# A change to a kernel

A Trainium2 kernel in Tile for eight cores. Each change is traced through the code before it is run; then its result is given, and at the end why.

## The kernel

This version passes the check below.

~~~python
import math
import concourse.bass as bass
import concourse.tile as tile
from concourse import mybir
ACT = mybir.ActivationFunctionType
OP = mybir.AluOpType
AX = mybir.AxisListType
F32 = mybir.dt.float32
F16 = mybir.dt.float16
BF = mybir.dt.bfloat16
E = mybir.EngineType
U32 = mybir.dt.uint32
I32 = mybir.dt.int32
SHARD = ("core_a", "core_b", "hbm")
MAGIC = 12582912.0
TWO_PI = 6.283185
T = 128
C = 112
def input_shard_spec():
    return {
        "x": (SHARD, None, None),
        "ctx_768": (SHARD, None, None),
        "L0_ffn_W1": (SHARD, None, None),
        "L0_ffn_b1": (SHARD, None),
        "L0_ffn_W2": (SHARD, None, None),
    }
def bcast(ap, parts):
    return ap.unsqueeze(0).broadcast_to([parts] + list(ap.shape))
def kernel(tc: tile.TileContext, ins: dict, outs: list) -> None:
    nc = tc.nc
    V, S, G, PE, SY = nc.vector, nc.scalar, nc.gpsimd, nc.tensor, nc.sync
    ins = {k: v[tuple(slice(None) for _ in v.shape)] for k, v in ins.items()}
    A = {k[8:]: v for k, v in ins.items() if k.startswith("L0_attn_")}
    X = {k[9:]: v for k, v in ins.items() if k.startswith("L0_xattn_")}
    Fn = {k[7:]: v for k, v in ins.items() if k.startswith("L0_ffn_")}
    x_in, ctx_in, out = ins["x"], ins["ctx_768"], outs[0][:, :, :]
    groups = [list(range(8))]
    with (
        tc.tile_pool(name="sb", bufs=1) as sb,
        tc.tile_pool(name="ps", bufs=1, space=bass.MemoryType.PSUM) as ps,
        tc.manual_schedule(engines={E.PE, E.Activation, E.DVE, E.SP}),
    ):
        def st(shape, dt, name):
            return sb.tile(shape, dt, name=name)
        psum = ps.tile([128, 8, 512], F32, name="psum")
        def pt(bank, shape, dt=F32):
            v = psum[0:shape[0], bank]
            v = v.bitcast(BF) if dt == BF else v
            v = v[:, 0:math.prod(shape[1:])]
            if len(shape) == 3:
                v = v.rearrange("p (a b) -> p a b", a=shape[1])
            if len(shape) == 4:
                v = v.rearrange("p (a b c) -> p a b c", a=shape[1], b=shape[2])
            return v
        x_bf = st([56, 2, 128], BF, "x_bf")
        SY.dma_start(out=x_bf[:], in_=x_in.rearrange("b l d -> l b d"))
        cw = st([4, 288], BF, "cw")
        S.dma_start(out=cw[:], in_=A["conv_w"].rearrange("j o c -> j (o c)"))
        S.preload_act_table_set("natural_log_exp_and_others")
        w_in = st([128, 288], BF, "w_in")
        SY.dma_start(out=w_in[:], in_=A["in_proj_w"])
        sl = st([T, 32], BF, "sl")
        SY.dma_start(out=sl[:, 0:28], in_=bcast(A["decay_slopes"], T))
        SY.dma_start(out=sl[:, 28:32], in_=bcast(A["anchor_slopes"], T))
        ssc = st([T, 32], BF, "ssc")
        SY.dma_start(out=ssc[:], in_=bcast(A["score_scale"], T))
        dl = st([T, 3], BF, "dl")
        SY.dma_start(out=dl[:], in_=bcast(A["deriv_logits"], T))
        th = st([T, 512], BF, "th")
        SY.dma_start(out=th[:], in_=bcast(A["theta"].flatten(), T))
        wq = st([128, 128], BF, "wq")
        SY.dma_start(out=wq[:], in_=X["Wq"])
        wk = st([96, 128], BF, "wk")
        SY.dma_start(out=wk[:], in_=X["Wk"])
        wo = st([128, 128], BF, "wo")
        SY.dma_start(out=wo[:], in_=A["out_proj_w"])
        w1 = st([128, 4, 128], BF, "w1")
        SY.dma_start(out=w1[:], in_=Fn["W1"].rearrange("e (p c) d -> p (e c) d", c=4))
        b1 = st([128, 4], BF, "b1")
        SY.dma_start(out=b1[:], in_=Fn["b1"].rearrange("e (p c) -> p (e c)", c=4))
        ctr = st([125, 2, 12, 96], BF, "ctr")
        SY.dma_start(out=ctr[:].rearrange("p b c d -> p b (c d)"), in_=ctx_in.rearrange("b (p c) d -> p b (c d)", c=12))
        w2 = st([128, 512], BF, "w2")
        SY.dma_start(out=w2[:], in_=Fn["W2"].rearrange("e d f -> d (e f)"))
        bq = st([128, 1], BF, "bq")
        SY.dma_start(out=bq[:], in_=X["bq"].unsqueeze(1))
        wv = st([96, 128], BF, "wv")
        SY.dma_start(out=wv[:], in_=X["Wv"])
        bvb = st([T, 128], BF, "bvb")
        SY.dma_start(out=bvb[:], in_=bcast(X["bv"], T))
        wr = st([8, 128], BF, "wr")
        SY.dma_start(out=wr[:], in_=Fn["Wr"])
        br = st([T, 8], BF, "br")
        SY.dma_start(out=br[:], in_=bcast(Fn["br"], T))
        b2 = st([8, 128], BF, "b2")
        SY.dma_start(out=b2[:], in_=Fn["b2"])
        gam = st([T, 128], BF, "gam")
        SY.dma_start(out=gam[:], in_=bcast(Fn["gamma"], T))
        bet = st([T, 128], BF, "bet")
        SY.dma_start(out=bet[:], in_=bcast(Fn["beta"], T))
        pool_order = tc.manual_schedule(engines={E.Pool})
        pool_order.__enter__()
        wz = st([128, 128], BF, "wz")
        V.memset(wz[:], 0.0)
        p_warm = pt(7, [128, 128])
        def warm(n):
            for _ in range(n):
                PE.matmul(p_warm[:], wz[:], wz[:], start=True, stop=True)
        idb = st([128, 128], BF, "idb")
        V.memset(idb[:], 1.0)
        G.affine_select(out=idb[:], in_=idb[:], pattern=[[1, 128]], compare_op=OP.is_equal,
                        fill=0.0, base=0, channel_multiplier=-1)
        par = st([T, 1], I32, "par")
        G.iota(par[:], pattern=[[0, 1]], base=0, channel_multiplier=1)
        cb = st([1, 288], BF, "cb")
        G.dma_start(out=cb[:], in_=A["conv_b"].unsqueeze(0))
        wri = st([4, 2, 16], BF, "wri")
        for r, k in enumerate(("W_re", "W_im")):
            G.dma_start(out=wri[:, r], in_=A[k].rearrange("(h m) o -> h (m o)", h=4))
        nsb = st([4, 2, 4], BF, "nsb")
        G.dma_start(out=nsb[:], in_=A["norm_scale"].rearrange("(r h m) -> h r m", r=2, h=4))
        xT = st([128, 128], BF, "xT")
        V.memset(xT[:], 0.0)
        zx, zg, zs = st([128, 131], BF, "zx"), st([128, 131], BF, "zg"), st([32, 131], BF, "zs")
        for z in (zx, zg, zs):
            V.memset(z[:, 0:3], 0.0)
        yg = st([128, T], BF, "yg")
        V.memset(yg[:], 0.0)
        ones = st([1, 128], BF, "ones")
        V.memset(ones[:], 1.0)
        epst = st([128, 1], F32, "epst")
        V.memset(epst[:], 1e-5)
        hpi = st([T, 1], F32, "hpi")
        V.memset(hpi[:], math.pi / 2)
        lnb = st([128, 1], F32, "lnb")
        V.memset(lnb[:], -10.0 * math.log(2.0))
        r2c = st([T, 128], BF, "r2c")
        tri = st([T, T], BF, "tri")
        V.memset(tri[:], 1.0)
        blk = st([128, 32, 4], BF, "blk")
        V.memset(blk[:], 1.0)
        pos0 = st([T, 1], I32, "pos0")
        V.tensor_scalar(pos0[:], par[:], 63, None, OP.bitwise_and)
        npos = st([T, 32], F32, "npos")
        V.tensor_scalar(npos[:, 0:28], pos0[:].broadcast_to([T, 28]), 55.0, -55.0, OP.min, OP.add)
        V.tensor_scalar(npos[:, 28:32], pos0[:].broadcast_to([T, 4]), 55.0, -1.0, OP.min, OP.mult)
        sel = st([4, 32, 4], BF, "sel")
        V.tensor_scalar(sel[:], idb[0:4, 0:4].unsqueeze(1).broadcast_to([4, 32, 4]), -1.0, None, OP.mult)
        cen = st([128, 128], BF, "cen")
        V.tensor_scalar(cen[:], idb[:], -1.0 / 128, None, OP.add)
        idf = st([128, 128], F32, "idf")
        V.tensor_copy(idf[:], idb[:])
        G.affine_select(out=tri[:], in_=tri[:], pattern=[[1, T]], compare_op=OP.is_ge,
                        fill=0.0, base=0, channel_multiplier=-1)
        G.memset(tri[0:64, 64:128], 0.0)
        cwT = st([128, 3, 4], F32, "cwT")
        dg = st([128, 4, 128], BF, "dg")
        wns4 = st([4, 8, 4], BF, "wns4")
        def pool_dg():
            G.tensor_tensor(dg[:], idb[:].unsqueeze(1).broadcast_to([128, 4, 128]), cwT[:, 1].unsqueeze(2).broadcast_to([128, 4, 128]), OP.mult)
        def pool_wns4():
            G.tensor_tensor(wns4[:], wri[:].rearrange("p r (m o) -> p (r m) o", o=4),
                            nsb[:].rearrange("p r m -> p (r m)").unsqueeze(2).broadcast_to([4, 8, 4]), OP.mult)
        def pool_blk():
            G.affine_select(out=blk[:], in_=blk[:], pattern=[[-4, 32], [0, 4]], compare_op=OP.is_ge,
                            fill=0.0, base=0, channel_multiplier=1)
            G.affine_select(out=blk[:], in_=blk[:], pattern=[[4, 32], [0, 4]], compare_op=OP.is_ge,
                            fill=0.0, base=3, channel_multiplier=-1)
        p_wn = pt(4, [128, 32], F32)
        wns = st([128, 8, 4], BF, "wns")
        bd = st([128, 8, 32, 4], BF, "bd")
        wn_mm = lambda: PE.matmul(p_wn[:], sel[:].rearrange("p k h -> p (k h)"), wns4[:].rearrange("p r o -> p (r o)"), start=True, stop=True)
        wn_cp = lambda: V.tensor_copy(wns[:].rearrange("p r o -> p (r o)"), p_wn[:])
        def pool_bd(r):
            G.tensor_tensor(bd[:, 4 * r:4 * r + 4], blk[:].unsqueeze(1).broadcast_to([128, 4, 32, 4]),
                            wns[:, 4 * r:4 * r + 4].unsqueeze(2).broadcast_to([128, 4, 32, 4]), OP.mult)
        w1m = st([128, 4, 128], BF, "w1m")
        def make_w1m():
            G.tensor_tensor(w1m[:, :, 0:127], w1[:, :, 0:127], w1[:, :, 127:128].broadcast_to([128, 4, 127]), OP.subtract)
            G.tensor_copy(w1m[:, :, 127], b1[:])
        bqx = st([128, 128], BF, "bqx")
        iot = st([T, 8], F32, "iot")
        warm(6)
        p_xT = pt(0, [128, 2, 64], BF)
        for b in range(2):
            PE.transpose(p_xT[:, b, 0:56], x_bf[:, b], idb[0:56, 0:56])
        p_cw = pt(3, [128, 3, 4], BF)
        for n in (2, 0, 1):
            c = min(128, 288 - 128 * n)
            PE.transpose(p_cw[0:c, n], cw[:, 128 * n:128 * n + c], idb[0:4, 0:4])
        V.tensor_copy(xT[:].rearrange("d (b l) -> d b l", b=2)[:, :, 0:56], p_xT[:, :, 0:56])
        V.tensor_copy(cwT[0:32, 2], p_cw[0:32, 2])
        V.tensor_copy(cwT[:, 0:2], p_cw[:, 0:2])
        ds = st([32, 4, 32], BF, "ds")
        V.tensor_tensor(ds[:], idb[0:32, 0:32].unsqueeze(1).broadcast_to([32, 4, 32]), cwT[0:32, 2].unsqueeze(2).broadcast_to([32, 4, 32]), OP.mult)
        dx = st([128, 4, 128], BF, "dx")
        for j in range(4):
            V.tensor_scalar(dx[:, j], idb[:], cwT[:, 0, j:j + 1], None, OP.mult)
        pool_dg()
        xTv = xT[:]
        p_zs, p_zx, p_zg = pt(4, [32, T]), pt(0, [128, T]), pt(6, [128, T])
        PE.matmul(p_zs[:], w_in[:, 256:288], xTv, start=True, stop=True)
        PE.matmul(p_zx[:], w_in[:, 0:128], xTv, start=True, stop=True)
        PE.matmul(p_zg[:], w_in[:, 128:256], xTv, start=True, stop=True)
        S.copy(zs[:, 3:131], p_zs[:])
        S.copy(zx[:, 3:131], p_zx[:])
        na = st([T, 32], F32, "na")
        S.activation(na[:], sl[:], ACT.Abs)
        sp = st([T, 32], F32, "sp")
        V.scalar_tensor_tensor(sp[:], sl[:], 0.0, npos[:], OP.max, OP.mult)
        p_sr = pt(5, [T, 32], F32)
        p_x = pt(1, [T, 128], F32)
        p_g = pt(2, [128, 2, 56])
        for j in range(4):
            PE.matmul(p_sr[:], zs[:, j:j + T], ds[:, j], start=j == 0, stop=False)
        PE.matmul(p_sr[:], ones[:], cb[:, 256:288], start=False, stop=True)
        PE.matmul(p_x[:], ones[:], cb[:, 0:128], start=True, stop=False)
        for j in range(4):
            PE.matmul(p_x[:], zx[:, j:j + T], dx[:, j], start=False, stop=j == 3)
        warm(8)
        spe = st([T, 32], F32, "spe")
        S.activation(spe[:], na[:], ACT.Exp, scale=-1.0)
        spl = st([T, 32], F32, "spl")
        S.activation(spl[:], spe[:], ACT.Ln, bias=1.0)
        S.copy(zg[:, 3:131], p_zg[:])
        s1 = st([T, 32], F32, "s1")
        V.tensor_tensor(s1[:], p_sr[:], ssc[:], OP.mult)
        s2 = st([T, 32], F32, "s2")
        V.tensor_scalar(s2[:], s1[:], 20.0, -20.0, OP.min, OP.max)
        dmx = st([T, 1], F32, "dmx")
        V.tensor_reduce(dmx[:], dl[:], AX.X, OP.max, negate=True)
        dec = st([T, 32], F32, "dec")
        V.tensor_tensor(dec[:], spl[:], npos[:], OP.mult)
        s3 = st([T, 32], F32, "s3")
        V.tensor_tensor(s3[:], s2[:], sp[:], OP.add)
        arg = st([T, 32], F32, "arg")
        V.tensor_tensor(arg[:], dec[:], s3[:], OP.add)
        de = st([T, 3], F32, "de")
        dsum = st([T, 1], F32, "dsum")
        S.activation(de[:], dl[:], ACT.Exp, bias=dmx[:], accum_out=dsum[:])
        pwx = st([T, 32, 4], BF, "pwx")
        S.activation(pwx[:], arg[:].unsqueeze(2).broadcast_to([T, 32, 4]), ACT.Exp)
        S.preload_act_table_set("silu_and_others")
        ph = st([T, 4, 128], F32, "ph")
        rr = st([T, 4, 128], F32, "rr")
        uu = st([T, 4, 128], F16, "uu")
        ua = st([T, 4, 128], F16, "ua")
        sc = st([T, 2, 2, 2, 128], BF, "sc")
        rem = st([T, 2, 4, 128], BF, "rem")
        thv = th[:].rearrange("t (k m) -> t m k", m=4)
        hsl = [slice(0, 2), slice(2, 4)]
        i16 = mybir.dt.int16
        xv = st([T, 128], F32, "xv")
        V.tensor_copy(xv[:], p_x[:])
        for hs in hsl:
            V.scalar_tensor_tensor(ph[:, hs], xv[:].unsqueeze(1).broadcast_to([T, 2, 128]), 1.0 / (2 * math.pi), thv[:, hs], OP.mult, OP.mult)
        for hs in hsl:
            V.tensor_scalar(rr[:, hs], ph[:, hs], MAGIC, MAGIC, OP.add, OP.subtract)
        pl = st([T, 3, 128], F32, "pl")
        pp = st([T, 128], BF, "pp")
        G.tensor_scalar(pl[:, 0], xv[:], de[:, 2:3], de[:, 1:2], OP.mult, OP.subtract)
        G.tensor_tensor(pl[:, 1], pl[:, 0], xv[:], OP.mult)
        pool_wns4()
        G.tensor_scalar(pl[:, 2], pl[:, 1], de[:, 0:1], None, OP.subtract)
        G.tensor_tensor(pp[:], pl[:, 2], pwx[:].rearrange("t k h -> t (k h)"), OP.mult)
        pool_blk()
        for hs in hsl:
            V.tensor_tensor(uu[:, hs], ph[:, hs], rr[:, hs], OP.subtract)
            V.tensor_scalar(ua[:, hs].bitcast(i16), uu[:, hs].bitcast(i16), 0x7FFF, None, OP.bitwise_and)
        for h, hs in enumerate(hsl):
            S.activation(sc[:, h, 1], uu[:, hs], ACT.Sin, scale=TWO_PI)
            S.activation(sc[:, h, 0], ua[:, hs], ACT.Sin, scale=-TWO_PI, bias=hpi[:])
        scl = 1.0 / math.sqrt(128.0)
        tri3 = tri[:].rearrange("p (b l) -> p b l", b=2)[:, :, 0:56]
        p_den = pt(3, [128, 2, 56])
        PE.matmul(p_den, pwx[:].rearrange("t k h -> t (k h)"), tri3, start=True, stop=True)
        p_den = pt(3, [128, C])
        warm(3)
        for j in range(4):
            PE.matmul(p_g, dg[:, j], zg[:, j:j + T].rearrange("p (b l) -> p b l", b=2)[:, :, 0:56], start=j == 0, stop=False)
        PE.matmul(p_g, cb[:, 128:256], ones[:].rearrange("p (b l) -> p b l", b=2)[:, :, 0:56], start=False, stop=True)
        p_g = pt(2, [128, C])
        ctxT = st([96, 2, 12, 125], BF, "ctxT")
        def ctx_tr(i):
            p = pt((5, 6, 4)[i], [96, 2, 4, 128], BF)
            for b in range(2):
                for c in range(4):
                    PE.transpose(p[:, b, c, 0:125], ctr[:, b, 4 * i + c], idb[0:125, 0:125])
            return p
        p_w3 = pt(6, [128, 3, 128], F32)
        PE.matmul(p_w3[:, 0], wq[:], cen[:], start=True, stop=True)
        PE.matmul(p_w3[:, 1], wo[:], idb[:], start=True, stop=True)
        PE.matmul(p_w3[:, 2, 0:96], wk[:], idb[0:96, 0:96], start=True, stop=True)
        wn_mm()
        warm(13)
        wn_cp()
        pool_bd(0)
        pool_bd(1)
        G.tensor_copy(bqx[:], bq[:].broadcast_to([128, 128]))
        make_w1m()
        wrc = st([8, 128], F32, "wrc")
        wrm = st([8, 2], F32, "wrm")
        wrT = st([128, 8], F32, "wrT")
        G.iota(iot[:], pattern=[[1, 8]], base=0, channel_multiplier=0, allow_small_or_imprecise_dtypes=True)
        gt = st([128, C], F32, "gt")
        S.activation(gt[:], p_g[:], ACT.Silu)
        S.preload_act_table_set("natural_log_exp_and_others")
        dn = st([128, C], F32, "dn")
        V.tensor_scalar(dn[:], p_den[:], 1e-4, dsum[:], OP.max, OP.mult)
        dn3 = st([128, C], F32, "dn3")
        V.scalar_tensor_tensor(dn3[:], dn[:], 32e-5, dn[:], OP.mult, OP.mult)
        for h in range(2):
            V.tensor_tensor(rem[:, h], sc[:, h].rearrange("t r m k -> t (r m) k"), pp[:].unsqueeze(1).broadcast_to([T, 4, 128]), OP.mult)
        num = st([128, 2, 4, C], BF, "num")
        sq = st([128, 2, 4, C], BF, "sq")
        p_n = []
        for h in range(2):
            p = pt(h, [128, 4, C])
            for m in range(4):
                PE.matmul(p[:, m].rearrange("p (b l) -> p b l", b=2), rem[:, h, m], tri3, start=True, stop=True)
            p_n.append(p)
        V.tensor_copy(num[:, 0], p_n[0][:])
        S.activation(sq[:, 1], p_n[1][:], ACT.Square)
        V.tensor_tensor(sq[:, 0], num[:, 0], num[:, 0], OP.mult)
        V.tensor_copy(num[:, 1], p_n[1][:])
        w3 = st([128, 3, 128], BF, "w3")
        wqT, woT, wkT = w3[:, 0], w3[:, 1], w3[:, 2, 0:96]
        S.copy(w3[:].rearrange("p a b -> p (a b)")[:, 0:352], p_w3[:].rearrange("p a b -> p (a b)")[:, 0:352])
        wrj = st([8, 128], F32, "wrj")
        S.activation(wrj[:], wr[:], ACT.Copy, accum_out=wrm[:, 0:1])
        G.tensor_scalar(wrm[:, 1:2], wrm[:, 0:1], -1.0 / 128, None, OP.mult)
        G.tensor_scalar(wrc[:], wr[:], wrm[:, 1:2], None, OP.add)
        pool_order.__exit__(None, None, None)
        p_t0 = ctx_tr(0)
        p_y = pt(2, [128, C])
        p_ms = pt(3, [128, C])
        blkf = blk[:].rearrange("p k o -> p (k o)")
        def y_mm(h):
            for n, (r, m) in enumerate([(0, 0), (0, 1), (1, 0), (1, 1)]):
                PE.matmul(p_y[:], bd[:, 4 * r + 2 * h + m].rearrange("p k o -> p (k o)"), num[:, h, 2 * r + m],
                          start=h == 0 and n == 0, stop=h == 1 and n == 3)
        PE.matmul(p_ms[:], idf[:], dn3[:], start=True, stop=False)
        for n in range(4):
            PE.matmul(p_ms[:], blkf, sq[:, 0, n], start=False, stop=False)
        for n in range(4):
            PE.matmul(p_ms[:], blkf, sq[:, 1, n], start=False, stop=n == 3)
        p_a = pt(4, [128, 96], F32)
        PE.matmul(p_a[:], wqT, wkT, start=True, stop=True)
        wa = st([128, 96], BF, "wa")
        y_mm(0)
        y_mm(1)
        wsh = st([128, 8, 128], BF, "wsh")
        wall = st([128, 8, 8, 128], BF, "wall")
        cwo = st([128, 2, 96], BF, "cwo")
        lv = st([128, C], F32, "lv")
        S.activation(lv[:], p_ms[:], ACT.Ln, scale=2.0 ** -25)
        S.copy(wa[:], p_a[:])
        gr = st([128, C], F32, "gr")
        S.activation(gr[:], lv[:], ACT.Exp, scale=-0.5, bias=lnb[:])
        p_b = pt(4, [128, 2, 96], F32)
        PE.matmul(p_b[:, 0], woT, wa[:], start=True, stop=True)
        PE.matmul(p_b[:, 1], bqx[:], wkT, start=True, stop=True)
        S.copy(cwo[:], p_b[:])
        S.copy(ctxT[:, :, 0:4], p_t0[:, :, :, 0:125])
        yg0 = st([128, C], F32, "yg0")
        V.tensor_tensor(yg0[:], p_y[:], gt[:], OP.mult)
        yg3 = lambda v: v.rearrange("p (b l) -> p b l", b=2)
        V.tensor_tensor(yg3(yg[:])[:, :, 0:56], yg3(yg0[:]), yg3(gr[:]), OP.mult)
        p_o = pt(0, [T, 128], F32)
        PE.matmul(p_o[:], xTv, idb[:], start=True, stop=False)
        p_q = pt(1, [96, T], F32)
        PE.matmul(p_q[:], wa[:], xTv, start=True, stop=False)
        p_t1 = ctx_tr(1)
        PE.matmul(p_o[:], yg[:], wo[:], start=False, stop=True)
        PE.matmul(p_q[:], cwo[:, 0], yg[:], start=False, stop=False)
        p_t2 = ctx_tr(2)
        p_w = pt(5, [128, 8, 128], BF)
        for c in range(4):
            PE.transpose(p_w[:, c], w1m[:, c], idb[:])
            PE.transpose(p_w[:, 4 + c], w2[:, c::4], idb[:])
        cnt = [0]
        def stats(src, eps=epst[:]):
            i = cnt[0] = cnt[0] + 1
            bs = st([T, 6], F32, f"bs{i}")
            V.bn_stats(bs[:], src)
            mv = st([T, 2], F32, f"mv{i}")
            V.bn_aggr(mv[:], bs[:])
            l = st([T, 1], F32, f"ll{i}")
            S.activation(l[:], mv[:, 1:2], ACT.Ln, bias=eps)
            return mv, l
        def rstd(l):
            rs = st([T, 1], F32, f"rs{cnt[0]}")
            S.activation(rs[:], l[:], ACT.Exp, scale=-0.5)
            return rs
        mv1, l1 = stats(p_o[:])
        V.tensor_copy(ctxT[:, :, 4:8], p_t1[:, :, :, 0:125])
        sd1 = st([T, 1], F32, "sd1")
        S.activation(sd1[:], l1[:], ACT.Exp, scale=0.5)
        rs1 = rstd(l1)
        zc = st([T, 96], BF, "zc")
        V.tensor_scalar(zc[:], cwo[:, 1], sd1[:], None, OP.mult)
        PE.matmul(p_q[:], zc[:], idb[:], start=False, stop=True)
        p_wr = pt(6, [128, 8], F32)
        PE.transpose(p_wr[:], wrc[:], idf[0:8, 0:8])
        S.copy(ctxT[:, :, 8:12], p_t2[:, :, :, 0:125])
        qk = st([96, T], BF, "qk")
        V.tensor_scalar(qk[:], p_q[:], scl, None, OP.mult)
        V.tensor_copy(wrT[:], p_wr[:])
        S.copy(wsh[:], p_w[:])
        with tc.collective(replica_groups=groups, shared_outs=[wall[:]], sems=1) as cc:
            (recv,) = cc.sems
            inc = cc.remote_dma_broadcast_einops(wall[:].rearrange("p e c f -> p e (c f)"), wsh[:].rearrange("p c f -> p (c f)"),
                                                 remote_sem=recv, repeat="R p f -> S p R f")
            cc.wait_inc(recv, inc, acquire=[wall[:]])
        nm = st([T, 3], F32, "nm")
        nb = st([T, 3], F32, "nb")
        ssum = st([T, 3], F32, "ssum")
        ex = st([T, 12, 125], BF, "ex")
        exT = st([125, 12, T], BF, "exT")
        octT = st([96, 3, T], BF, "octT")
        x1 = st([T, 128], F32, "x1")
        x1v = st([T, 128], F32, "x1v")
        p_s = [pt(b, [T, 500]) for b in (2, 3, 1)]
        p_e = [pt(b, [125, 4, T], BF) for b in (4, 6, 5)]
        p_oc = [pt(b, [96, T]) for b in (2, 3, 0)]
        p_O = [pt(b, [T, 128]) for b in (1, 2, 3)]
        def scores(i):
            for b in range(2):
                PE.matmul(p_s[i][64 * b:64 * b + 64], qk[:, 64 * b:64 * b + 64], ctxT[:, b, 4 * i:4 * i + 4].rearrange("d c p -> d (c p)"),
                          start=True, stop=True)
        def smax(i):
            V.tensor_reduce(nm[:, i:i + 1], p_s[i], AX.X, OP.max, negate=True)
            if i == 0:
                V.tensor_tensor(nb[:, 0:1], nm[:, 0:1], rs1[:], OP.mult)
            else:
                V.scalar_tensor_tensor(nb[:, i:i + 1], nm[:, i:i + 1], rs1[:], nb[:, i - 1:i], OP.mult, OP.min)
        def sexp(i):
            S.activation(ex[:, 4 * i:4 * i + 4].rearrange("q c p -> q (c p)"), p_s[i], ACT.Exp, bias=nb[:, i:i + 1],
                         scale=rs1[:], accum_out=ssum[:, i:i + 1])
        def extr(i):
            for c in range(4):
                PE.transpose(p_e[i][:, c], ex[:, 4 * i + c], idb[:])
        def excp(i, ts=slice(0, T)):
            V.tensor_copy(exT[:, 4 * i:4 * i + 4, ts], p_e[i][:, :, ts])
        def pctx(i, bs=(0, 1)):
            for b in bs:
                for c in range(4):
                    PE.matmul(p_oc[i][:, 64 * b:64 * b + 64], ctr[:, b, 4 * i + c], exT[:, 4 * i + c, 64 * b:64 * b + 64], start=c == 0, stop=c == 3)
        def pv(i):
            PE.matmul(p_O[i], octT[:, i], wv[:], start=True, stop=True)
        V.tensor_scalar(x1[:], p_o[:], mv1[:, 0:1], rs1[:], OP.subtract, OP.mult)
        scores(0)
        scores(1)
        scores(2)
        warm(10)
        smax(0)
        sexp(0)
        smax(1)
        sexp(1)
        smax(2)
        sexp(2)
        ff = st([T, 2], F32, "ff")
        S.activation(ff[:], nb[:, 0:2], ACT.Exp, scale=-1.0, bias=nb[:, 2:3])
        extr(0)
        warm(6)
        excp(0)
        extr(1)
        warm(2)
        V.tensor_tensor(x1v[:], x1[:], bvb[:], OP.add)
        excp(1)
        pctx(0)
        extr(2)
        S.copy(octT[:, 0], p_oc[0])
        pctx(1)
        sa = st([T, 3], F32, "sa")
        V.scalar_tensor_tensor(sa[:, 0:1], ssum[:, 0:1], ff[:, 0:1], ssum[:, 2:3], OP.mult, OP.add)
        excp(2, slice(0, 64))
        V.scalar_tensor_tensor(sa[:, 1:2], ssum[:, 1:2], ff[:, 1:2], sa[:, 0:1], OP.mult, OP.add)
        excp(2, slice(64, T))
        S.copy(octT[:, 1], p_oc[1])
        pv(0)
        pctx(2, (0,))
        pctx(2, (1,))
        pv(1)
        o0 = st([T, 128], F32, "o0")
        S.activation(o0[:], p_O[0], ACT.Copy, scale=ff[:, 0:1])
        S.copy(octT[:, 2], p_oc[2])
        a0 = st([T, 128], F32, "a0")
        V.scalar_tensor_tensor(a0[:], x1v[:], sa[:, 1:2], o0[:], OP.mult, OP.add)
        a1 = st([T, 128], F32, "a1")
        V.scalar_tensor_tensor(a1[:], p_O[1], ff[:, 1:2], a0[:], OP.mult, OP.add)
        warm(3)
        pv(2)
        warm(9)
        r2 = st([T, 128], F32, "r2")
        V.tensor_tensor(r2[:], p_O[2], a1[:], OP.add)
        V.scalar_tensor_tensor(sa[:, 2:3], sa[:, 1:2], 1e-5, sa[:, 1:2], OP.mult, OP.mult)
        mv2, l2 = stats(r2[:], sa[:, 2:3])
        S.activation(r2c[:, 127:128], l2[:], ACT.Exp, scale=0.5)
        p_r2 = pt(4, [128, T], F32)
        PE.transpose(p_r2[:], r2[:], idf[:])
        warm(6)
        r2T = st([128, T], F32, "r2T")
        V.tensor_copy(r2T[:], p_r2[:])
        V.tensor_scalar(r2c[:, 0:127], r2[:, 0:127], mv2[:, 0:1], None, OP.subtract)
        rs2 = rstd(l2)
        p_lg = pt(6, [T, 8], F32)
        PE.matmul(p_lg[:], r2T[:], wrT[:], start=True, stop=True)
        p_x2b = pt(1, [128, T], BF)
        PE.transpose(p_x2b[:], r2c[:], idb[:])
        x2T = st([128, T], BF, "x2T")
        S.copy(x2T[:], p_x2b[:])
        warm(2)
        hT = st([128, 8, 4, T], BF, "hT")
        p_h = [None] * 8
        def first(e):
            p_h[e] = pt((0, 2, 3, 1)[e % 4], [128, 4, T])
            for c in range(4):
                PE.matmul(p_h[e][:, c], wall[:, e, c], x2T[:], start=True, stop=True)
        def relu(e, eng):
            if eng is S:
                S.activation(hT[:, e], p_h[e][:], ACT.Relu)
            else:
                V.tensor_scalar(hT[:, e], p_h[e][:], 0.0, None, OP.max)
        p_oe = [None] * 8
        def second(e):
            p_oe[e] = pt((5, 4, 6)[e % 3], [T, 128])
            for c in range(4):
                PE.matmul(p_oe[e][:], hT[:, e, c], wall[:, e, 4 + c], start=c == 0, stop=c == 3)
        x2 = st([T, 128], F32, "x2")
        xbt = st([T, 128], F32, "xbt")
        lg = st([T, 8], F32, "lg")
        V.scalar_tensor_tensor(lg[:], p_lg[:], rs2[:], br[:], OP.mult, OP.add)
        mx = st([T, 8], F32, "mx")
        V.max(mx[:], lg[:])
        nm1 = st([T, 1], F32, "nm1")
        V.tensor_scalar(nm1[:], mx[:, 0:1], -1.0, None, OP.mult)
        ix = st([T, 8], U32, "ix")
        V.max_index(ix[:], mx[:], lg[:])
        ew = st([T, 1], F32, "ew")
        S.activation(ew[:], mx[:, 1:2], ACT.Exp, bias=nm1[:])
        G.tensor_scalar(x2[:], r2[:], mv2[:, 0:1], rs2[:], OP.subtract, OP.mult)
        G.tensor_tensor(xbt[:], x2[:], bet[:], OP.add)
        ixf = st([T, 2], F32, "ixf")
        V.tensor_copy(ixf[:], ix[:, 0:2])
        ra = st([T, 8], F32, "ra")
        rb = st([T, 8], F32, "rb")
        rw = st([T, 8], F32, "rw")
        rwb = st([T, 8], F32, "rwb")
        ew1 = st([T, 1], F32, "ew1")
        V.tensor_scalar(ew1[:], ew[:], 1.0, None, OP.add)
        V.tensor_scalar(ra[:], iot[:], ixf[:, 0:1], None, OP.is_equal)
        tw1 = st([T, 1], F32, "tw1")
        V.reciprocal(tw1[:], ew1[:])
        V.tensor_scalar(rb[:], iot[:], ixf[:, 1:2], ew[:], OP.is_equal, OP.mult)
        rab = st([T, 8], F32, "rab")
        V.tensor_tensor(rab[:], ra[:], rb[:], OP.add)
        V.tensor_scalar(rw[:], rab[:], tw1[:], rs2[:], OP.mult, OP.mult)
        V.tensor_scalar(rwb[:], rab[:], tw1[:], None, OP.mult)
        acc = [None, None]
        def combine(e):
            old, nacc = acc[e % 2], st([T, 128], F32, f"acc{e}")
            V.scalar_tensor_tensor(nacc[:], p_oe[e], rw[:, e:e + 1], old, OP.mult, OP.add)
            acc[e % 2] = nacc[:]
        accb = st([T, 128], F32, "accb")
        acc[0], acc[1] = x2[:], accb[:]
        p_rT = psum[0:8, 7, 128:256]
        p_b2 = psum[0:T, 7, 256:384]
        rT = st([8, T], BF, "rT")
        for e in range(4):
            first(e)
        relu(0, S)
        relu(1, S)
        second(0)
        first(4)
        PE.transpose(p_rT, rwb[:], idf[:])
        relu(2, S)
        relu(3, V)
        second(1)
        first(5)
        S.copy(rT[:], p_rT)
        PE.matmul(p_b2, rT[:], b2[:], start=True, stop=True)
        relu(4, S)
        S.copy(accb[:], p_b2)
        combine(0)
        second(2)
        first(6)
        combine(1)
        relu(5, S)
        second(3)
        relu(6, S)
        first(7)
        relu(7, S)
        for e in range(4, 8):
            combine(e - 2)
            second(e)
        combine(6)
        combine(7)
        accs = st([T, 128], F32, "accs")
        V.tensor_tensor(accs[:], acc[0], acc[1], OP.add)
        acc = accs[:]
        mv3, l3 = stats(acc)
        rs3 = rstd(l3)
        y4 = st([T, 128], F32, "y4")
        V.scalar_tensor_tensor(y4[:], acc, mv3[:, 0:1], gam[:], OP.subtract, OP.mult)
        y5 = st([T, 128], F32, "y5")
        V.scalar_tensor_tensor(y5[:], y4[:], rs3[:], xbt[:], OP.mult, OP.add)
        mv4, l4 = stats(y5[:])
        rs4 = rstd(l4)
        mine = st([T, 128], BF, "mine")
        V.tensor_scalar(mine[:], y5[:], mv4[:, 0:1], rs4[:], OP.subtract, OP.mult)
        every = st([64, 8, 2, 128], BF, "every")
        with tc.collective(replica_groups=groups, shared_outs=[every[:]], sems=1) as cc:
            (recv,) = cc.sems
            inc = cc.remote_dma_broadcast_einops(every[:], mine[:], remote_sem=recv, repeat="R (p q) f -> S p R q f", sizes={"q": 2})
            cc.wait_inc(recv, inc, acquire=[every[:]])
        for b in range(2):
            (SY, S)[b].dma_start(out=out.rearrange("(r b) (l q) d -> b l r (q d)", b=2, q=2)[b],
                                 in_=every[32 * b:32 * b + 28].rearrange("p r q d -> p r (q d)"))
~~~

## The check

Each version is built for the chip and then run in the instruction-level simulator with its race detector on. The run must end, and the outputs must be finite and agree with the reference within bounds. A version can fail by a data race, a semaphore race, a deadlock, NaN or inf, wrong values, a read of memory that it has not written, or a refusal by the build. The simulator fills memory that was never written with NaN and refuses most reads of bytes that still belong to an earlier tile. Tile gives a tile its slot at its first write; tiles of one tag take their slots in the order in which the code first writes them, while other ready work may be reordered; a deadlock over slots is found when the kernel is built.

## Change 1, to the kernel above

~~~diff
--- before.py
+++ after.py
@@ -68,18 +68,23 @@
         SY.dma_start(out=dl[:], in_=bcast(A["deriv_logits"], T))
         th = st([T, 512], BF, "th")
         SY.dma_start(out=th[:], in_=bcast(A["theta"].flatten(), T))
+        wri = st([4, 2, 16], BF, "wri")
+        for r, k in enumerate(("W_re", "W_im")):
+            SY.dma_start(out=wri[:, r], in_=A[k].rearrange("(h m) o -> h (m o)", h=4))
+        nsb = st([4, 2, 4], BF, "nsb")
+        SY.dma_start(out=nsb[:], in_=A["norm_scale"].rearrange("(r h m) -> h r m", r=2, h=4))
         wq = st([128, 128], BF, "wq")
         SY.dma_start(out=wq[:], in_=X["Wq"])
         wk = st([96, 128], BF, "wk")
         SY.dma_start(out=wk[:], in_=X["Wk"])
         wo = st([128, 128], BF, "wo")
         SY.dma_start(out=wo[:], in_=A["out_proj_w"])
+        ctr = st([125, 2, 12, 96], BF, "ctr")
+        SY.dma_start(out=ctr[:].rearrange("p b c d -> p b (c d)"), in_=ctx_in.rearrange("b (p c) d -> p b (c d)", c=12))
         w1 = st([128, 4, 128], BF, "w1")
         SY.dma_start(out=w1[:], in_=Fn["W1"].rearrange("e (p c) d -> p (e c) d", c=4))
         b1 = st([128, 4], BF, "b1")
         SY.dma_start(out=b1[:], in_=Fn["b1"].rearrange("e (p c) -> p (e c)", c=4))
-        ctr = st([125, 2, 12, 96], BF, "ctr")
-        SY.dma_start(out=ctr[:].rearrange("p b c d -> p b (c d)"), in_=ctx_in.rearrange("b (p c) d -> p b (c d)", c=12))
         w2 = st([128, 512], BF, "w2")
         SY.dma_start(out=w2[:], in_=Fn["W2"].rearrange("e d f -> d (e f)"))
         bq = st([128, 1], BF, "bq")
@@ -114,11 +119,6 @@
         G.iota(par[:], pattern=[[0, 1]], base=0, channel_multiplier=1)
         cb = st([1, 288], BF, "cb")
         G.dma_start(out=cb[:], in_=A["conv_b"].unsqueeze(0))
-        wri = st([4, 2, 16], BF, "wri")
-        for r, k in enumerate(("W_re", "W_im")):
-            G.dma_start(out=wri[:, r], in_=A[k].rearrange("(h m) o -> h (m o)", h=4))
-        nsb = st([4, 2, 4], BF, "nsb")
-        G.dma_start(out=nsb[:], in_=A["norm_scale"].rearrange("(r h m) -> h r m", r=2, h=4))
         xT = st([128, 128], BF, "xT")
         V.memset(xT[:], 0.0)
         zx, zg, zs = st([128, 131], BF, "zx"), st([128, 131], BF, "zg"), st([32, 131], BF, "zs")
@@ -153,6 +153,10 @@
         G.affine_select(out=tri[:], in_=tri[:], pattern=[[1, T]], compare_op=OP.is_ge,
                         fill=0.0, base=0, channel_multiplier=-1)
         G.memset(tri[0:64, 64:128], 0.0)
+        G.affine_select(out=blk[:], in_=blk[:], pattern=[[-4, 32], [0, 4]], compare_op=OP.is_ge,
+                        fill=0.0, base=0, channel_multiplier=1)
+        G.affine_select(out=blk[:], in_=blk[:], pattern=[[4, 32], [0, 4]], compare_op=OP.is_ge,
+                        fill=0.0, base=3, channel_multiplier=-1)
         cwT = st([128, 3, 4], F32, "cwT")
         dg = st([128, 4, 128], BF, "dg")
         wns4 = st([4, 8, 4], BF, "wns4")
@@ -161,11 +165,6 @@
         def pool_wns4():
             G.tensor_tensor(wns4[:], wri[:].rearrange("p r (m o) -> p (r m) o", o=4),
                             nsb[:].rearrange("p r m -> p (r m)").unsqueeze(2).broadcast_to([4, 8, 4]), OP.mult)
-        def pool_blk():
-            G.affine_select(out=blk[:], in_=blk[:], pattern=[[-4, 32], [0, 4]], compare_op=OP.is_ge,
-                            fill=0.0, base=0, channel_multiplier=1)
-            G.affine_select(out=blk[:], in_=blk[:], pattern=[[4, 32], [0, 4]], compare_op=OP.is_ge,
-                            fill=0.0, base=3, channel_multiplier=-1)
         p_wn = pt(4, [128, 32], F32)
         wns = st([128, 8, 4], BF, "wns")
         bd = st([128, 8, 32, 4], BF, "bd")
@@ -217,12 +216,16 @@
         PE.matmul(p_x[:], ones[:], cb[:, 0:128], start=True, stop=False)
         for j in range(4):
             PE.matmul(p_x[:], zx[:, j:j + T], dx[:, j], start=False, stop=j == 3)
-        warm(8)
         spe = st([T, 32], F32, "spe")
         S.activation(spe[:], na[:], ACT.Exp, scale=-1.0)
         spl = st([T, 32], F32, "spl")
         S.activation(spl[:], spe[:], ACT.Ln, bias=1.0)
         S.copy(zg[:, 3:131], p_zg[:])
+        for j in range(4):
+            PE.matmul(p_g, dg[:, j], zg[:, j:j + T].rearrange("p (b l) -> p b l", b=2)[:, :, 0:56], start=j == 0, stop=False)
+        PE.matmul(p_g, cb[:, 128:256], ones[:].rearrange("p (b l) -> p b l", b=2)[:, :, 0:56], start=False, stop=True)
+        p_g = pt(2, [128, C])
+        warm(6)
         s1 = st([T, 32], F32, "s1")
         V.tensor_tensor(s1[:], p_sr[:], ssc[:], OP.mult)
         s2 = st([T, 32], F32, "s2")
@@ -233,8 +236,10 @@
         V.tensor_tensor(dec[:], spl[:], npos[:], OP.mult)
         s3 = st([T, 32], F32, "s3")
         V.tensor_tensor(s3[:], s2[:], sp[:], OP.add)
+        xv = st([T, 128], F32, "xv")
         arg = st([T, 32], F32, "arg")
         V.tensor_tensor(arg[:], dec[:], s3[:], OP.add)
+        V.tensor_copy(xv[:], p_x[:])
         de = st([T, 3], F32, "de")
         dsum = st([T, 1], F32, "dsum")
         S.activation(de[:], dl[:], ACT.Exp, bias=dmx[:], accum_out=dsum[:])
@@ -250,36 +255,26 @@
         thv = th[:].rearrange("t (k m) -> t m k", m=4)
         hsl = [slice(0, 2), slice(2, 4)]
         i16 = mybir.dt.int16
-        xv = st([T, 128], F32, "xv")
-        V.tensor_copy(xv[:], p_x[:])
         for hs in hsl:
-            V.scalar_tensor_tensor(ph[:, hs], xv[:].unsqueeze(1).broadcast_to([T, 2, 128]), 1.0 / (2 * math.pi), thv[:, hs], OP.mult, OP.mult)
+            V.scalar_tensor_tensor(ph[:, hs], p_x[:].unsqueeze(1).broadcast_to([T, 2, 128]), 1.0 / (2 * math.pi), thv[:, hs], OP.mult, OP.mult)
         for hs in hsl:
             V.tensor_scalar(rr[:, hs], ph[:, hs], MAGIC, MAGIC, OP.add, OP.subtract)
-        pl = st([T, 3, 128], F32, "pl")
+        pl = st([T, 2, 128], F32, "pl")
         pp = st([T, 128], BF, "pp")
         G.tensor_scalar(pl[:, 0], xv[:], de[:, 2:3], de[:, 1:2], OP.mult, OP.subtract)
         G.tensor_tensor(pl[:, 1], pl[:, 0], xv[:], OP.mult)
         pool_wns4()
-        G.tensor_scalar(pl[:, 2], pl[:, 1], de[:, 0:1], None, OP.subtract)
-        G.tensor_tensor(pp[:], pl[:, 2], pwx[:].rearrange("t k h -> t (k h)"), OP.mult)
-        pool_blk()
-        for hs in hsl:
-            V.tensor_tensor(uu[:, hs], ph[:, hs], rr[:, hs], OP.subtract)
-            V.tensor_scalar(ua[:, hs].bitcast(i16), uu[:, hs].bitcast(i16), 0x7FFF, None, OP.bitwise_and)
-        for h, hs in enumerate(hsl):
-            S.activation(sc[:, h, 1], uu[:, hs], ACT.Sin, scale=TWO_PI)
-            S.activation(sc[:, h, 0], ua[:, hs], ACT.Sin, scale=-TWO_PI, bias=hpi[:])
+        V.tensor_tensor(uu[:, 0:2], ph[:, 0:2], rr[:, 0:2], OP.subtract)
+        V.tensor_scalar(ua[:, 0:2].bitcast(i16), uu[:, 0:2].bitcast(i16), 0x7FFF, None, OP.bitwise_and)
+        V.tensor_tensor(uu[:, 2:4], ph[:, 2:4], rr[:, 2:4], OP.subtract)
+        V.scalar_tensor_tensor(pp[:], pl[:, 1], de[:, 0:1], pwx[:].rearrange("t k h -> t (k h)"), OP.subtract, OP.mult)
+        V.tensor_scalar(ua[:, 2:4].bitcast(i16), uu[:, 2:4].bitcast(i16), 0x7FFF, None, OP.bitwise_and)
         scl = 1.0 / math.sqrt(128.0)
         tri3 = tri[:].rearrange("p (b l) -> p b l", b=2)[:, :, 0:56]
         p_den = pt(3, [128, 2, 56])
         PE.matmul(p_den, pwx[:].rearrange("t k h -> t (k h)"), tri3, start=True, stop=True)
         p_den = pt(3, [128, C])
         warm(3)
-        for j in range(4):
-            PE.matmul(p_g, dg[:, j], zg[:, j:j + T].rearrange("p (b l) -> p b l", b=2)[:, :, 0:56], start=j == 0, stop=False)
-        PE.matmul(p_g, cb[:, 128:256], ones[:].rearrange("p (b l) -> p b l", b=2)[:, :, 0:56], start=False, stop=True)
-        p_g = pt(2, [128, C])
         ctxT = st([96, 2, 12, 125], BF, "ctxT")
         def ctx_tr(i):
             p = pt((5, 6, 4)[i], [96, 2, 4, 128], BF)
@@ -287,11 +282,11 @@
                 for c in range(4):
                     PE.transpose(p[:, b, c, 0:125], ctr[:, b, 4 * i + c], idb[0:125, 0:125])
             return p
+        wn_mm()
         p_w3 = pt(6, [128, 3, 128], F32)
         PE.matmul(p_w3[:, 0], wq[:], cen[:], start=True, stop=True)
         PE.matmul(p_w3[:, 1], wo[:], idb[:], start=True, stop=True)
         PE.matmul(p_w3[:, 2, 0:96], wk[:], idb[0:96, 0:96], start=True, stop=True)
-        wn_mm()
         warm(13)
         wn_cp()
         pool_bd(0)
@@ -304,13 +299,17 @@
         G.iota(iot[:], pattern=[[1, 8]], base=0, channel_multiplier=0, allow_small_or_imprecise_dtypes=True)
         gt = st([128, C], F32, "gt")
         S.activation(gt[:], p_g[:], ACT.Silu)
+        for h, hs in enumerate(hsl):
+            S.activation(sc[:, h, 1], uu[:, hs], ACT.Sin, scale=TWO_PI)
+            S.activation(sc[:, h, 0], ua[:, hs], ACT.Sin, scale=-TWO_PI, bias=hpi[:])
         S.preload_act_table_set("natural_log_exp_and_others")
         dn = st([128, C], F32, "dn")
+        dn3 = st([128, C], F32, "dn3")
+        def make_rem(h):
+            V.tensor_tensor(rem[:, h], sc[:, h].rearrange("t r m k -> t (r m) k"), pp[:].unsqueeze(1).broadcast_to([T, 4, 128]), OP.mult)
+        make_rem(0)
         V.tensor_scalar(dn[:], p_den[:], 1e-4, dsum[:], OP.max, OP.mult)
-        dn3 = st([128, C], F32, "dn3")
-        V.scalar_tensor_tensor(dn3[:], dn[:], 32e-5, dn[:], OP.mult, OP.mult)
-        for h in range(2):
-            V.tensor_tensor(rem[:, h], sc[:, h].rearrange("t r m k -> t (r m) k"), pp[:].unsqueeze(1).broadcast_to([T, 4, 128]), OP.mult)
+        make_rem(1)
         num = st([128, 2, 4, C], BF, "num")
         sq = st([128, 2, 4, C], BF, "sq")
         p_n = []
@@ -320,9 +319,10 @@
                 PE.matmul(p[:, m].rearrange("p (b l) -> p b l", b=2), rem[:, h, m], tri3, start=True, stop=True)
             p_n.append(p)
         V.tensor_copy(num[:, 0], p_n[0][:])
-        S.activation(sq[:, 1], p_n[1][:], ACT.Square)
-        V.tensor_tensor(sq[:, 0], num[:, 0], num[:, 0], OP.mult)
+        S.activation(sq[:, 0], num[:, 0], ACT.Square)
         V.tensor_copy(num[:, 1], p_n[1][:])
+        V.scalar_tensor_tensor(dn3[:], dn[:], 32e-5, dn[:], OP.mult, OP.mult)
+        V.tensor_tensor(sq[:, 1], num[:, 1], num[:, 1], OP.mult)
         w3 = st([128, 3, 128], BF, "w3")
         wqT, woT, wkT = w3[:, 0], w3[:, 1], w3[:, 2, 0:96]
         S.copy(w3[:].rearrange("p a b -> p (a b)")[:, 0:352], p_w3[:].rearrange("p a b -> p (a b)")[:, 0:352])
~~~

### Trace

**Step 1. The hunks in order.**
- SP queue: `wri` (two DMAs) and `nsb` (one DMA) now load from `SY`, and `ctr` loads before `w1` and `b1`.
- Pool queue: the same three loads are removed.
- `blk`: its two `affine_select` calls are inlined after `tri`, and the definition of `pool_blk` goes.
- PE: the five `p_g` matmuls (bank 2) move up behind `S.copy(zg...)`, and `warm(8)` becomes `warm(6)` (bank 7).
- `xv`: its copy from `p_x` (bank 1) moves before `de`.
- `ph` now reads `p_x` from PSUM.
- `pl` shrinks to `[T, 2, 128]`, and `pp` becomes one Vector instruction.
- The `uu`/`ua` loop is unrolled with `pp` inside it, and the Sins move.
- `wn_mm` (bank 4) goes ahead of `p_w3` (bank 6).
- ScalarE: `gt` comes first, then the four Sins, then the table preload.
- DVE: `make_rem(0)`, `dn`, `make_rem(1)`. `dn3` moves behind the `num` copies.
- `sq[:, 0]` moves to ScalarE from SBUF and `sq[:, 1]` to DVE from SBUF.

**Step 2. The moved loads.** Can `SY` carry them? `wri[:, r]` is `[4, 16]`, and its source `h (m o)` is four contiguous runs of 16. `nsb` is `[4, 2, 4]` from strides 16 for h over... The flat index is r·16 + h·4 + m, so h steps 4, r steps 16 and m steps 1, all in bounds of 32 elements. Dim 0 is the partition on the SBUF side. The descriptor counts are tiny.

A cast would need the GpSimd queue. The dtypes of `W_re`, `W_im` and `norm_scale` are not printed. Other attention weights, such as `in_proj_w` and `decay_slopes`, enter BF tiles through `SY`, so nothing printed shows a cast here. The only reader is `pool_wns4`, which comes later in the code. Its dependency on the DMAs is a tile access that Tile turns into a wait.

**Step 3. `ctr`.** Its first reader is `ctx_tr(0)`, far below. The tile name and shape are unchanged. `w1` and `b1` are still loaded before `make_w1m`.

**Step 4. `blk`.** Is it initialised before the selects? `V.memset(blk[:], 1.0)` stands above `pos0`, and the selects stand below `tri`. The two selects keep their order. First they keep p−4k ≥ 0, then 3+4k−p ≥ 0, leaving p in 4k..4k+3. `pool_bd` and `blkf` read it later. The only call of `pool_blk` is removed with its definition, so no dangling name remains.

**Step 5. `p_g` moved up.** Are its operands ready?
- `dg` is written by `pool_dg()`, called after `dx`.
- `zg[:, 0:3]` has its memset, and `zg[:, 3:131]` is written by `S.copy(zg[:, 3:131], p_zg[:])` directly above. At j = 0 columns 0..127 are read, and at j = 3 columns 3..130, the last one.
- `cb` and `ones` precede.

Bank 2 has no earlier group. `start=j == 0` opens it, and the bias matmul with `stop=True` closes it. No other group opens in bank 2 until `p_y`, which follows the `gt` read. The view is `[128, 2, 56]` for the writes, then rebound to `[128, 112]` over the same 112 columns.

**Step 6. Could PE and ScalarE now block each other?** PE waits for `zg`, whose copy waits on `p_zg`, and that matmul is issued before `p_sr`. ScalarE's earlier Exp and Ln wait only on `na` and `spe`. `pwx` follows on ScalarE and needs `arg`, which needs `s1`, which needs `p_sr`. All of that is issued on PE before `p_g`. Every edge points backward in code order, so no cycle forms.

**Step 7. `p_x` read directly.** `scalar_tensor_tensor` takes `p_x` from PSUM and `thv` from SBUF. The Trainium skill allows a VectorE instruction at most one tensor input from PSUM, so this is legal. The multiplier is an immediate. The broadcast gives `[T, 2, 128]`, matching `ph[:, hs]`.

Who overwrites bank 1 next? `p_n[1]` does. Its matmuls read `rem[:, 1]`, which is downstream of `ph` through `uu` and `sc`, so all bank-1 readers in that chain come first. The `xv` copy precedes `ph` on the same in-order DVE, and Tile also tracks bank accesses across engines on `psum`.

**Step 8. `pp`.** The old form was `pl2 = pl1 - de0` and `pp = pl2 * pwx`. The new one is `(pl[:, 1] - de[:, 0:1]) * pwx`, the same formula rounded once to BF. `pl[:, 2]` has no reader left, so two planes suffice. `pl[:, 1]` comes from Pool and `pwx` from ScalarE. Both are tile dependencies with writers above. All SBUF inputs start at partition 0, so the quadrant hang does not arise.

**Step 9. `uu`/`ua` by hand.** The order is uu[0:2], ua[0:2], uu[2:4], pp, ua[2:4]. Each `ua` half reads its own `uu` half, already written. The same-engine reads after writes here need a wait or an explicit drain, and Tile supplies the waits. DVE waiting at `pp` for Pool needs only `xv` and `de`, both earlier, so Pool cannot be waiting on the later `ua`.

**Step 10. ScalarE tables.** Does Sin still sit under its set? The order is preload silu, Silu, four Sins, preload natural_log. Both functions ran between these two preloads before, and both still do. `Square` stays after the second preload, as does the old Square.

**Step 11. `wn_mm` and bank 4.** `wns4` is written by `pool_wns4()` above and `sel` earlier. The previous bank 4 content, `p_zs`, was read by `S.copy(zs...)`, and Tile orders that against the write. `p_w3` in bank 6 follows the `zg` copy of `p_zg`. `wn_cp` still follows `wn_mm`, before `ctx_tr(2)`, `p_a` and `p_b` reuse bank 4.

**Step 12. `rem`, `dn`, `sq`.** `make_rem(h)` reads `sc[:, h]`, where both r planes are written by the Sins above, and `pp`. `dn` reads `p_den` before `p_ms` reopens bank 3. `dn3` is written before the `idf` matmul that reads it.

`sq[:, 0]` reads `num[:, 0]` after its copy, and `sq[:, 1]` reads `num[:, 1]` after its copy. Is precision lost? `sq[:, 1]` now squares BF-rounded values, exactly as `sq[:, 0]` already did. The relative error is about 2⁻⁸ per term, averaged by the `blkf` sum, and the numerator `num` carries the same rounding. `blkf` sums all eight planes as before.

Both `p_n` banks now have DVE as sole reader, ahead of `p_o` in bank 0 and `p_q` in bank 1.

**Step 13. Weighing.** No reader was found ahead of its writer, no bank is shared by two open groups, and no operand is illegal. The riskiest new access is the direct PSUM read of `p_x`, closed by `p_n[1]` depending on `rem[:, 1]`, which depends on `ph`. A smaller residue is the unprinted dtype of the loads moved to `SY`. The forecast is a pass.

Verdict before the run: it passes the check (chance of passing: 90 in 100).

### Result

The version passed the check.

## Why change 1 passed

A near version read memory that it had not written, or went out of bounds:

~~~text
concourse.bass_interp.WorkerFailure: Worker process crashed during simulation: 1 (exit code 1), 2 (exit code 1), 4 (exit code 1), 5 (exit code 1), 6 (exit code 1), 7 (exit code 1), 8 (exit code 1)
Worker 1 raised RuntimeError: Attempt to read data for sbuf tensor zg_168 (id: 36) accessed memory that's partially uninitialized
(The other workers' errors are in this exception's `raised`, and on stderr.)
~~~

From that version to this one:

~~~diff
--- before.py
+++ after.py
@@ -217,4 +217,9 @@
         for j in range(4):
             PE.matmul(p_x[:], zx[:, j:j + T], dx[:, j], start=False, stop=j == 3)
+        spe = st([T, 32], F32, "spe")
+        S.activation(spe[:], na[:], ACT.Exp, scale=-1.0)
+        spl = st([T, 32], F32, "spl")
+        S.activation(spl[:], spe[:], ACT.Ln, bias=1.0)
+        S.copy(zg[:, 3:131], p_zg[:])
         for j in range(4):
             PE.matmul(p_g, dg[:, j], zg[:, j:j + T].rearrange("p (b l) -> p b l", b=2)[:, :, 0:56], start=j == 0, stop=False)
@@ -222,9 +227,4 @@
         p_g = pt(2, [128, C])
         warm(6)
-        spe = st([T, 32], F32, "spe")
-        S.activation(spe[:], na[:], ACT.Exp, scale=-1.0)
-        spl = st([T, 32], F32, "spl")
-        S.activation(spl[:], spe[:], ACT.Ln, bias=1.0)
-        S.copy(zg[:, 3:131], p_zg[:])
         s1 = st([T, 32], F32, "s1")
         V.tensor_tensor(s1[:], p_sr[:], ssc[:], OP.mult)
~~~

The riskiest move is the `p_g` group, pulled up towards the matmuls on `p_x`. Its moving operand is `zg[:, j:j + T]` cut to `[:, :, 0:56]`. At j = 0 that is columns 0..55 and 64..119, while the early memset `z[:, 0:3]` fills only columns 0..2. The rest comes from `S.copy(zg[:, 3:131], p_zg[:])`. Here that copy is written above the `p_g` loop, so the matmuls depend on it.

In the near version the loop stood above `spe`, `spl` and the copy. Tile builds a read-after-write dependency from accesses already traced, and a later write cannot serve an earlier read. The message says `zg_168` was "partially uninitialized", which fits three filled columns. It does not name the instruction; likely it is the j = 0 matmul on `dg[:, 0]`. The lines that differ only move `spe`, `spl` and the copy across the loop.

The deciding rule, that a reader must follow its writer in the code, rests on how Tile tracks accesses, with the message confirming the unwritten read. In the first kernel the same matmuls stood far below the copy. The near version was not run on a chip.

The trace in hindsight. The forecast was right. Step 5 decided it by quoting the copy "directly above" the loop.

Step 5 has a false count: "At j = 0 columns 0..127 are read, and at j = 3 columns 3..130". The `0:56` cut leaves 0..55 and 64..119 at j = 0, and 3..58 and 67..122 at j = 3. Every one of those columns is still written, so the conclusion stands.

Step 2 rested on dtypes not printed for `W_re`, `W_im` and `norm_scale`; the pass settles that the build accepts these loads on `SY`. The pass also settles, for the simulator, the direct `p_x` read of step 7 and the rounded squares of step 12.

To carry over. When a matmul group is moved earlier, check for each operand that the full write, and not merely a memset of its padding columns, still stands above the first read in the code.
